# Attention, layer normalisation, and mixture of experts with a shared expert

A Trainium2 kernel in Tile, and a series of changes to it. Each change is traced through the code, then its result is given.

The kernel projects two sequences of 1024 tokens, runs attention in 32 units of block and head group, normalises into `x1_d`, routes each token to six of 32 experts, and adds a shared expert and the routed experts into `acc_d` before a last normalisation. Inside `tc.manual_schedule` every engine runs its instructions in the order in which the Python code traces them; `background`, `events` and `stream` interleave generators into the attention loop, and a yield only decides what is traced next. Most SBUF tiles share two tags, `s4` with 39 slots of 4 KiB and `s2` with 18 slots of 2 KiB, and matmuls write PSUM banks of the tags `sc`, `mx`, `o` and `m`. Semaphores for reads and writes of tiles and DRAM tensors are generated from the tracked accesses, and a tile's first write waits until a slot of its tag has been released by all readers of an earlier tile. A wait for a slot is harmless if the releasing work is traced earlier, and closes a circle if that work is queued behind the wait.

## The inputs

The reference program's inputs, by name, type and shape:

~~~text
L0_attn_hidden_state: float32 [2, 1024, 512]
L0_attn_Wq: float32 [512, 512]
L0_attn_bq: float32 [512]
L0_attn_Wk: float32 [512, 128]
L0_attn_bk: float32 [128]
L0_attn_Wv: float32 [512, 128]
L0_attn_bv: float32 [128]
L0_attn_Wo: float32 [512, 512]
L0_attn_bo: float32 [512]
L0_ffn_gate_w: float32 [32, 512]
L0_ffn_w_gate_up: float32 [32, 512, 704]
L0_ffn_w_down: float32 [32, 352, 512]
L0_ffn_ws_gate_up: float32 [512, 1408]
L0_ffn_ws_down: float32 [704, 512]
~~~

## The kernel

This version passes the check below.

~~~python
from collections import defaultdict
from contextlib import ExitStack
import concourse.bass as bass
import concourse.tile as tile
from concourse import mybir
from concourse.bass import ds, ts
from concourse.masks import make_identity, make_upper_triangular
from concourse._compat import with_exitstack
F32 = mybir.dt.float32
F32R = mybir.dt.float32r
F16 = mybir.dt.float16
BF16 = mybir.dt.bfloat16
I32 = mybir.dt.int32
U32 = mybir.dt.uint32
AF = mybir.ActivationFunctionType
ALU = mybir.AluOpType
AX = mybir.AxisListType
PSUM = bass.MemoryType.PSUM
DRAM = bass.MemoryType.DRAM
ENGINES = {getattr(mybir.EngineType, n) for n in ("PE", "SP", "Activation", "DVE", "Pool")}
P = 128
NB, S, D = 2, 1024, 512
T = NB * S
NT = T // P
KC = D // P
NH, NG, HD = 32, 8, 16
TB = 512
NBLK, BT = T // TB, TB // P
E, K, C, I = 32, 6, 96, 352
GR, EG, TG = 8, 4, 3
SH = 2 * I
NSF = 6
SCALE = 16.0
EPS = 1e-5
XW = D + E
NROW = T + C
EL = 5
LEAD = 12
@with_exitstack
def attention_moe_kernel(ctx: ExitStack, tc: tile.TileContext, a: dict):
    nc = tc.nc
    const = ctx.enter_context(tc.tile_pool(name="const", bufs=1))
    mem = ctx.enter_context(tc.tile_pool(name="mem", bufs=1))
    sp = ctx.enter_context(tc.tile_pool(name="sp", bufs=3))
    dram = ctx.enter_context(tc.tile_pool(name="dram", bufs=1, space=DRAM))
    psum = ctx.enter_context(tc.tile_pool(name="psum", bufs=1, space=PSUM))
    def s4(shape, dtype, name):
        return mem.tile(shape, dtype, tag="s4", bufs=NS4, name=name)
    def s2(shape, dtype, name):
        return mem.tile(shape, dtype, tag="s2", bufs=NS2, name=name)
    turns = []
    def bank(tag, shape, name, dtype=F32):
        if tag == "m" and turns:
            turns.append(turns.pop(0))
            tag = turns[0]
        return psum.tile(shape, dtype, tag=tag, bufs={"sc": 3, "mx": 3, "o": 1, "m": 1}[tag], name=name)
    def fixed_tile(name, shape, dtype=F32):
        return const.tile(shape, dtype, tag=name, name=name)
    def dtile(name, shape, dtype=F32):
        return dram.tile(shape, dtype, tag=name, name=name)
    x1_d = dtile("x1_d", [NROW, XW])
    acc_d = dtile("acc_d", [NROW, D])
    x1T_d = [dtile(f"x1T_d{k}", [P, KC, TB]) for k in range(NBLK)]
    qd = [[dtile(f"qd{k}_{c}", [3, P, TB], BF16) for c in range(KC)] for k in range(NBLK)]
    kd = [dtile(f"kd{b}", [3, P, S], BF16) for b in range(NB)]
    od = [dtile(f"od{i}", [P, TB]) for i in range(4)]
    rd = [dtile(f"rd{i}", [4, TB]) for i in range(4)]
    wsrc = a["wqkv"].rearrange("(c p) n -> p c n", p=P)
    xsrc = a["xT"].rearrange("(c p) t -> p c t", p=P)
    def fetch_pairs(name, src):
        tiles = []
        for h in range(2):
            st = s4([P, 2, 512], F32, f"{name}{h}")
            nc.sync.dma_start(out=st, in_=src[:, ts(h, 2), :])
            tiles.append(st)
        return [tiles[c // 2][:, c % 2, :] for c in range(KC)]
    st_kv = s4([P, KC, 2 * P], F32, "st_kv")
    nc.sync.dma_start(out=st_kv, in_=wsrc[:, :, 0 : 2 * P])
    st_x = {k: fetch_pairs(f"st_x{k}", xsrc[:, :, ts(k, TB)]) for k in range(2)}
    st_q = fetch_pairs("st_q", wsrc[:, :, 2 * P :])
    b_sb = fixed_tile("b_sb", [P, 6])
    nc.sync.dma_start(out=b_sb, in_=a["bqkv"])
    bo_sb = fixed_tile("bo_sb", [P, D])
    nc.sync.dma_start(out=bo_sb, in_=a["bo"].broadcast_to([P, D]))
    gw_sb = fixed_tile("gw_sb", [P, KC, E])
    nc.sync.dma_start(out=gw_sb, in_=a["gwT"].rearrange("(c p) e -> p c e", p=P))
    ident = fixed_tile("ident", [P, P])
    make_identity(nc, ident)
    identb = fixed_tile("identb", [P, P], BF16)
    nc.vector.tensor_copy(identb, ident)
    estack = fixed_tile("estack", [P, E])
    nc.vector.tensor_reduce(estack, ident.rearrange("p (c e) -> p e c", e=E), AX.X, ALU.add)
    eps = fixed_tile("eps", [P, 1])
    nc.gpsimd.memset(eps, EPS)
    mhalf = fixed_tile("mhalf", [P, 1])
    nc.gpsimd.memset(mhalf, -0.5)
    V = []
    for b in range(NB):
        V.append([s4([P, 4, NG, 32], F32, f"v{b}_{h}") for h in range(2)])
        for h in range(2):
            nc.gpsimd.memset(V[b][h], 1.0)
    kpair = [s4([99, 2, S], BF16, f"kst{i}") for i in range(2)]
    for kp in kpair:
        nc.gpsimd.memset(kp[96:99, :, :], 1.0)
    def kst(u):
        return kpair[(u % 4) // 2][:, u % 2, :]
    def split(pair, src, how="av"):
        hi, lo = pair
        if how[0] == "a":
            nc.scalar.copy(hi, src)
        elif how[0] == "v":
            nc.vector.tensor_copy(hi, src)
        else:
            nc.gpsimd.tensor_scalar(hi, src, 1.0, 0.0, ALU.mult, ALU.add)
        (nc.vector if how[1] == "v" else nc.gpsimd).tensor_tensor(lo, src, hi.bitcast(F32), ALU.subtract)
    def pair(name, n=512, rows=P):
        t = (s4 if n > 256 else s2)([P, 2, n], F32R, name)
        return t[:rows, 0, :], t[:rows, 1, :]
    def products(ps, weights, data):
        n = len(weights)
        k = 0
        for (wh, wl), (dh, dl) in zip(weights, data):
            for l, r in ((wh, dh), (wl, dh), (wh, dl)):
                nc.tensor.matmul(ps, lhsT=l, rhs=r, start=(k == 0), stop=(k == 3 * n - 1))
                k += 1
                yield 1
    def cut(p, cols):
        return p[0][:, cols], p[1][:, cols]
    wkv = [pair(f"wkv{c}", 256) for c in range(KC)]
    wq = [pair(f"wq{c}") for c in range(KC)]
    xs = {}
    def split_x(k, how):
        xs[k] = [pair(f"x{k}_{c}") for c in range(KC)]
        for c in range(KC):
            split(xs[k][c], st_x[k][c], how)
    def project_in(k, m, fast, tag="m"):
        w = [cut(wkv[c], ts(m, P)) if m < 2 else cut(wq[c], ts(m - 2, P)) for c in range(KC)]
        ps = bank(tag, [P, TB], f"pp{k}_{m}")
        yield from products(ps, w, xs[k])
        bias = b_sb[:, m : m + 1]
        if m == 1:
            vT = s2([P, TB], F32, f"vT{k}")
            nc.scalar.activation(vT, ps, AF.Identity, bias=bias)
            yield -1
            pt = bank(tag, [P, BT, P], f"pvt{k}")
            for i in range(BT):
                nc.tensor.transpose(pt[:, i, :], vT[:, ts(i, P)], ident)
                yield 1
            nc.scalar.copy(
                V[k // 2][k % 2][:, :, :, 0:HD], pt.rearrange("p i (g d) -> p i g d", d=HD)
            )
            return
        p3 = s4([P, 3, TB], BF16, f"p3_{k}_{m}")
        r = s2([P, TB], F32, f"r{k}_{m}")
        if fast:
            nc.scalar.activation(p3[:, 0, :], ps, AF.Identity, bias=bias)
            nc.vector.scalar_tensor_tensor(r, ps, bias, p3[:, 0, :], ALU.add, ALU.subtract)
        else:
            q = s2([P, TB], F32, f"q{k}_{m}")
            nc.scalar.activation(q, ps, AF.Identity, bias=bias)
            nc.gpsimd.tensor_scalar(p3[:, 0, :], q, 1.0, 0.0, ALU.mult, ALU.add)
            nc.gpsimd.tensor_tensor(r, q, p3[:, 0, :], ALU.subtract)
        nc.gpsimd.tensor_scalar(p3[:, 1, :], r, 1.0, 0.0, ALU.mult, ALU.add)
        nc.gpsimd.tensor_tensor(p3[:, 2, :], r, p3[:, 1, :], ALU.subtract)
        if not fast:
            yield -2
        dst = kd[k // 2][:, :, ts(k % 2, TB)] if m == 0 else qd[k][m - 2]
        nc.sync.dma_start(out=dst.rearrange("n p t -> p n t"), in_=p3)
    units = [(k, g) for k in range(NBLK) for g in range(NG)]
    NU = len(units)
    done = defaultdict(int)
    qst, maxima, o_ps, chunk, att, x1T, kept = {}, {}, {}, {}, {}, {}, {}
    def fetch_stacks(u):
        k, g = units[u]
        src = kd[k // 2][:, ds(g * HD, HD), :]
        for r0, n, p in ((0, 3, 0), (48, 2, 1), (80, 1, 2)):
            nc.sync.dma_start(
                out=kst(u)[r0 : r0 + n * HD, :], in_=src[p : p + 1].broadcast_to([n, HD, S])
            )
        q = s4([99, 4, TB], BF16, f"qst{u}")
        qst[u] = q
        src = qd[k][g // 2][:, ts(g % 2, 64), :]
        for r0, n in ((0, 3), (48, 2), (80, 1)):
            nc.sync.dma_start(
                out=q[r0 : r0 + n * HD, :, :].rearrange("r j t -> r (j t)"),
                in_=src[0:n].rearrange("n (d j) t -> n d (j t)", j=4),
            )
    def max_steps(u, i):
        if i == 0:
            maxima[u] = sp.tile([P, 4, BT, 2], F32, tag="mx", name=f"mx{u}")
        qt = i // 2
        for j in (2 * (i % 2), 2 * (i % 2) + 1):
            for h in range(2):
                ps = bank("mx", [P, 512], f"pm{u}_{i}_{j}_{h}")
                nc.tensor.matmul(
                    ps, lhsT=qst[u][0:96, j, ts(qt, P)], rhs=kst(u)[0:96, ts(h, 512)], start=True, stop=True
                )
                nc.vector.tensor_reduce(maxima[u][:, j, qt, h : h + 1], ps, AX.X, ALU.max)
                yield
    def max_place(u):
        neg = sp.tile([P, 16], F32, tag="neg", name=f"neg{u}")
        nc.vector.tensor_reduce(
            neg, maxima.pop(u).rearrange("p j q h -> p (j q) h"), AX.X, ALU.max, negate=True
        )
        n3 = sp.tile([P, 3, 16], BF16, tag="n3", name=f"n3_{u}")
        nc.gpsimd.tensor_scalar(n3[:, 0, :], neg, 1.0, 0.0, ALU.mult, ALU.add)
        r = sp.tile([P, 16], F32, tag="nr", name=f"nr{u}")
        nc.gpsimd.tensor_tensor(r, neg, n3[:, 0, :], ALU.subtract)
        nc.gpsimd.tensor_scalar(n3[:, 1, :], r, 1.0, 0.0, ALU.mult, ALU.add)
        nc.gpsimd.tensor_tensor(n3[:, 2, :], r, n3[:, 1, :], ALU.subtract)
        yield
        yield
        pt = bank("mx", [48, P], f"pn{u}", BF16)
        nc.tensor.transpose(pt, n3.rearrange("p n c -> p (n c)"), identb)
        nT = sp.tile([48, P], BF16, tag="nT", name=f"nT{u}")
        nc.scalar.copy(nT, pt)
        yield
        nc.sync.dma_start(out=qst[u][96:99, :, :].rearrange("n j (q t) -> n (j q) t", t=P), in_=nT)
    def scores(u, kt, j, es):
        ps = bank("sc", [P, 512], f"ps{u}_{kt}_{j}")
        nc.tensor.matmul(ps, lhsT=kst(u)[:, ts(kt, P)], rhs=qst[u][:, j, :], start=True, stop=True)
        if j % 2 == 0:
            es.append(s4([P, 2, 512], F32, f"e{u}_{kt}_{j}"))
        nc.scalar.activation(es[-1][:, j % 2, :], ps, AF.Exp, scale=1.0 / HD**0.5)
    def weigh(u, kt, es):
        k, g = units[u]
        if kt == 0:
            o_ps[u] = bank("o", [P, TB], f"po{u}")
        for j in range(4):
            nc.tensor.matmul(
                o_ps[u][32 * j : 32 * j + 32, :],
                lhsT=V[k // 2][kt // 4][:, kt % 4, g, :],
                rhs=es[j // 2][:, j % 2, :],
                start=(kt == 0),
                stop=(kt == 7),
            )
    def leave(u):
        k, g = units[u]
        c, s = g // 2, g % 2
        half = slice(64 * s, 64 * s + 64)
        o = s2([P, TB], F32, f"o{u}")
        nc.scalar.copy(o, o_ps.pop(u))
        yield
        o_d, r_d = od[u % 4], rd[u % 4]
        nc.sync.dma_start(out=o_d, in_=o)
        yield
        rows = o_d.rearrange("(j r) t -> j r t", r=32)
        den = sp.tile([P, 16], F32, tag="den", name=f"den{u}")
        nc.sync.dma_start(out=den, in_=rows[:, HD, :].rearrange("j (q t) -> j q t", t=16))
        if s == 0:
            chunk[k, c] = s2([P, TB], F32, f"un{k}_{c}"), s2([P, TB], F32, f"rec{k}_{c}")
        un, rec = chunk[k, c]
        nc.sync.dma_start(out=un[half, :], in_=rows[:, 0:HD, :])
        yield
        rden = sp.tile([P, 16], F32, tag="rden", name=f"rden{u}")
        nc.vector.reciprocal(rden, den)
        nc.sync.dma_start(out=r_d.rearrange("j (q t) -> (j q) t", t=16), in_=rden)
        yield
        nc.sync.dma_start(out=rec[half, :], in_=r_d.unsqueeze(1).broadcast_to([4, HD, TB]))
        yield
        if s:
            att[k, c] = pair(f"at{k}_{c}")
            t = s2([P, TB], F32, f"t{k}_{c}")
            nc.gpsimd.tensor_tensor(t, un, rec, ALU.mult)
            split(att[k, c], t, "pp")
            del chunk[k, c]
    wo = []
    def load_wo():
        st = fetch_pairs("st_wo", a["wo"].rearrange("(c p) n -> p c n", p=P))
        yield
        yield
        for c in range(KC):
            wo.append(pair(f"wo{c}"))
            split(wo[c], st[c], "ap")
            yield
    def stats(y, name):
        st = sp.tile([P, 6], F32, tag="st", name=f"st_{name}")
        nc.vector.bn_stats(st, y)
        mv = sp.tile([P, 2], F32, tag="mv", bufs=6, name=f"mv_{name}")
        nc.vector.bn_aggr(mv, st)
        s = sp.tile([P, 2], F32, tag="ns", bufs=6, name=f"ns_{name}")
        nc.gpsimd.tensor_tensor(s[:, 1:2], mv[:, 1:2], eps, ALU.add)
        nc.gpsimd.tensor_tensor(s[:, 0:1], s[:, 1:2], mhalf, ALU.pow)
        return mv[:, 0:1], s[:, 0:1]
    def project_out(k, i):
        t = BT * k + i
        xr = s2([P, D], F32, f"xr{t}")
        nc.sync.dma_start(out=xr, in_=a["x"][ts(t, P), :])
        yield -2
        nc.gpsimd.tensor_tensor(xr, xr, bo_sb, ALU.add)
        ps = bank("m", [P, D], f"pj{t}")
        yield from products(ps, [cut(att[k, c], ts(i, P)) for c in range(KC)], wo)
        y = s2([P, D], F32, f"y{t}")
        nc.vector.tensor_tensor(y, ps, xr, ALU.add)
        yield -1
        mean, rstd = stats(y, f"a{t}")
        yield -2
        nc.vector.tensor_scalar(y, y, mean, rstd, ALU.subtract, ALU.mult)
        yield -1
        nc.sync.dma_start(out=x1_d[ts(t, P), 0:D], in_=y)
        if i == 0:
            x1T[k] = [s4([P, 2, TB], F32, f"x1T{k}_{h}") for h in range(2)]
        ps = bank("m", [P, KC, P], f"px{t}")
        for c in range(KC):
            nc.tensor.transpose(ps[:, c, :], y[:, ts(c, P)], ident)
            yield 1
        for h in range(2):
            nc.scalar.copy(x1T[k][h][:, :, ts(i, P)], ps[:, ts(h, 2), :])
        done["x1T", k] += 1
    logits = fixed_tile("logits", [P, NT, E])
    def route(k):
        while done["x1T", k] < BT:
            yield -1
        for h in range(2):
            nc.sync.dma_start(out=x1T_d[k][:, ts(h, 2), :], in_=x1T[k][h])
        ps = bank("m", [P, TB], f"pr{k}")
        for c in range(KC):
            nc.tensor.matmul(
                ps[32 * c : 32 * c + 32, :],
                lhsT=gw_sb[:, c, :],
                rhs=x1T[k][c // 2][:, c % 2, :],
                start=True,
                stop=True,
            )
        l4 = s2([P, TB], F32, f"l4_{k}")
        nc.scalar.copy(l4, ps)
        yield 4
        yield -1
        pl = bank("m", [P, BT, E], f"pl{k}")
        for i in range(BT):
            nc.tensor.matmul(pl[:, i, :], lhsT=l4[:, ts(i, P)], rhs=estack, start=True, stop=True)
            yield 2
        nc.vector.tensor_copy(logits[:, ts(k, BT), :], pl)
        done["logits", k] = 1
    def integers(name, n, base=0, step=1, channel=0, dtype=F32):
        i = s2([P, n], I32, f"{name}_i")
        nc.gpsimd.iota(i, pattern=[[step, n]], base=base, channel_multiplier=channel)
        f = fixed_tile(name, [P, n], dtype)
        nc.gpsimd.tensor_copy(f, i)
        return f
    col_e = integers("col_e", E)
    col_c = integers("col_c", C, dtype=F16)
    tok1 = integers("tok1", NT, base=1, step=P, channel=1)
    spare_row = integers("spare_row", 1, base=T, channel=1)
    tri32 = s2([P, P], F32, "tri32")
    make_upper_triangular(nc, tri32, val=1.0, diag=False)
    tri = fixed_tile("tri", [P, P], BF16)
    nc.gpsimd.tensor_copy(tri, tri32)
    ones = fixed_tile("ones", [P, P], BF16)
    nc.gpsimd.memset(ones, 1.0)
    taken = fixed_tile("taken", [P, NT + 1, E], BF16)
    nc.gpsimd.memset(taken[:, 0, :], 0.0)
    ids = fixed_tile("ids", [C, E])
    nc.gpsimd.memset(ids, 0.0)
    rows = fixed_tile("rows", [C, E], I32)
    def choose(k):
        def small(name, shape, dtype=F32):
            return sp.tile([P] + shape, dtype, tag=name, bufs=1, name=f"{name}{k}")
        while not done["logits", k]:
            yield -1
        lg = logits[:, ts(k, BT), :]
        gs = small("gs", [BT, GR])
        nc.vector.tensor_reduce(
            gs.rearrange("p t g -> p (t g)"), lg.rearrange("p t (g e) -> p (t g) e", e=EG), AX.X, ALU.max
        )
        gv = small("gv", [BT, 8])
        gi = small("gi", [BT, 8], U32)
        for t in range(BT):
            nc.vector.max(gv[:, t, :], gs[:, t, :])
            nc.vector.max_index(gi[:, t, :], gv[:, t, :], gs[:, t, :])
        gif = small("gif", [BT, TG])
        nc.vector.tensor_copy(gif, gi[:, :, 0:TG])
        one_g = small("one_g", [BT, TG, GR])
        nc.vector.tensor_tensor(
            one_g.rearrange("p t k g -> p (t k) g"),
            col_e[:, :GR].unsqueeze(1).broadcast_to([P, BT * TG, GR]),
            gif.rearrange("p t k -> p (t k)").unsqueeze(2).broadcast_to([P, BT * TG, GR]),
            ALU.is_equal,
        )
        keep_g = small("keep_g", [BT, GR])
        nc.vector.tensor_reduce(keep_g, one_g.rearrange("p t k g -> p t g k"), AX.X, ALU.add)
        masked = small("masked", [BT, E])
        nc.vector.tensor_tensor(
            masked.rearrange("p t (g e) -> p (t g) e", e=EG),
            lg.rearrange("p t (g e) -> p (t g) e", e=EG),
            keep_g.rearrange("p t g -> p (t g)").unsqueeze(2).broadcast_to([P, BT * GR, EG]),
            ALU.mult,
        )
        nc.vector.tensor_scalar(masked, masked, 0.0, None, ALU.add)
        yield -1
        tv = small("tv", [BT, 8])
        ti = small("ti", [BT, 8], U32)
        for t in range(BT):
            nc.vector.max(tv[:, t, :], masked[:, t, :])
            nc.vector.max_index(ti[:, t, :], tv[:, t, :], masked[:, t, :])
        tif = small("tif", [BT, K])
        nc.vector.tensor_copy(tif, ti[:, :, 0:K])
        ex = small("ex", [BT, E])
        nc.vector.tensor_tensor(ex, masked, tv[:, :, 0:1].broadcast_to([P, BT, E]), ALU.subtract)
        hot = s2([P, BT * K, E], F16, f"hot{k}")
        nc.vector.tensor_tensor(
            hot,
            col_e.unsqueeze(1).broadcast_to([P, BT * K, E]),
            tif.rearrange("p t k -> p (t k)").unsqueeze(2).broadcast_to([P, BT * K, E]),
            ALU.is_equal,
        )
        yield -1
        nc.scalar.activation(ex, ex, AF.Exp)
        yield -1
        den = small("rt_den", [BT])
        nc.vector.tensor_reduce(den, ex, AX.X, ALU.add)
        nc.vector.reciprocal(den, den)
        nc.vector.tensor_scalar(den, den, SCALE, None, ALU.mult)
        nc.vector.tensor_tensor(ex, ex, den.unsqueeze(2).broadcast_to([P, BT, E]), ALU.mult)
        sel = small("sel", [BT, E], BF16)
        with nc.allow_low_precision("zeros and ones"):
            nc.vector.tensor_reduce(sel, hot.rearrange("p (t k) e -> p t e k", k=K), AX.X, ALU.add)
        for t in range(BT):
            n = BT * k + t
            nc.gpsimd.tensor_tensor(taken[:, n + 1, :], taken[:, n, :], sel[:, t, :], ALU.add)
        what = small("what", [BT * K, E], F16)
        for t in range(BT):
            n = BT * k + t
            nc.gpsimd.tensor_tensor(
                what[:, ts(t, K), :],
                hot[:, ts(t, K), :],
                tok1[:, n : n + 1].unsqueeze(2).broadcast_to([P, K, E]),
                ALU.mult,
            )
        yield -2
        nc.sync.dma_start(
            out=x1_d[ts(k, TB), D:XW].rearrange("(t p) e -> p t e", p=P), in_=ex
        )
        ps = bank("m", [P, BT, E], f"pos{k}")
        flat = ps.rearrange("p t e -> p (t e)")
        nc.tensor.matmul(flat, lhsT=tri, rhs=sel.rearrange("p t e -> p (t e)"), start=True, stop=False)
        nc.tensor.matmul(
            flat,
            lhsT=ones,
            rhs=taken[:, ts(k, BT), :].rearrange("p t e -> p (t e)"),
            start=False,
            stop=True,
        )
        yield 1
        yield -1
        pos = small("pos", [BT, E])
        nc.vector.tensor_copy(pos, ps)
        yield -1
        for t in range(BT):
            nc.gpsimd.tensor_tensor(
                hot[:, ts(t, K), :],
                hot[:, ts(t, K), :],
                pos[:, t : t + 1, :].broadcast_to([P, K, E]),
                ALU.mult,
            )
        yield -1
        slot = small("slot", [BT * K], F16)
        with nc.allow_low_precision("integers up to 2048"):
            nc.vector.tensor_reduce(slot, hot, AX.X, ALU.add)
        yield -1
        where = []
        for h in range(3):
            w = s2([P, BT * K // 3, C], F16, f"where{k}_{h}")
            nc.vector.tensor_tensor(
                w,
                col_c.unsqueeze(1).broadcast_to([P, BT * K // 3, C]),
                slot[:, ts(h, BT * K // 3)].unsqueeze(2).broadcast_to([P, BT * K // 3, C]),
                ALU.is_equal,
            )
            where.append(w)
            yield -1
        ps = bank("m", [P, E], f"ids{k}")
        n = BT * K
        for j in range(n):
            nc.tensor.matmul(
                ps[:C, :],
                lhsT=where[3 * j // n][:, j % (n // 3), :],
                rhs=what[:, j, :],
                start=(j == 0),
                stop=(j == n - 1),
            )
            yield 0.25
        nc.vector.tensor_tensor(ids, ids, ps[:C, :], ALU.add)
        if k == NBLK - 1:
            none = small("none", [E])
            nc.vector.tensor_scalar(none[:C], ids, 0.0, None, ALU.is_equal)
            nc.vector.tensor_scalar(none[:C], none[:C], spare_row[:C], None, ALU.mult)
            nc.vector.tensor_tensor(ids, ids, none[:C], ALU.add)
            nc.vector.tensor_scalar(ids, ids, -1.0, None, ALU.add)
            nc.vector.tensor_copy(rows, ids)
            done["rows"] = 1
    def choose_all():
        for k in range(NBLK):
            yield from choose(k)
    wsrc_gu = a["wsgu"].rearrange("(c p) n -> p c n", p=P)
    NF = SH * 2 // P
    wsg, wsd, hs, staged = {}, {}, {}, {}
    def shared_fetch(f):
        staged[f] = s2([P, KC, P], F32, f"st_sg{f}")
        nc.sync.dma_start(out=staged[f], in_=wsrc_gu[:, :, ts(f, P)])
    def shared_weights(f, how="av"):
        t = s4([P, 2, KC, P], F32R, f"wsg{f}")
        split((t[:, 0], t[:, 1]), staged.pop(f), how)
        wsg[f] = [(t[:, 0, c, :], t[:, 1, c, :]) for c in range(KC)]
    def chunk_rows(n):
        return slice(0, P) if n < NSF - 1 else slice(64, P)
    def shared_fetch_down(n):
        r = chunk_rows(n)
        staged["d", n] = s2([P, D], F32, f"st_sd{n}")
        nc.sync.dma_start(out=staged["d", n][r, :], in_=a["wsdn"][ds(n * P, r.stop - r.start), :])
    def shared_weights_down(n):
        r = chunk_rows(n)
        t = tuple(x[r, :] for x in pair(f"wsd{n}"))
        split(t, staged.pop(("d", n))[r, :], "av")
        wsd[n] = t
    def shared_fetch_data(k):
        st_x[k] = fetch_pairs(f"st_y{k}", x1T_d[k])
    def shared_up(k, n):
        if n < NSF - 1:
            pg, pu = bank("mx", [P, TB], f"sg{k}_{n}"), bank("mx", [P, TB], f"su{k}_{n}")
            yield from products(pg, wsg[2 * n], xs[k])
            yield from products(pu, wsg[2 * n + 1], xs[k])
            m0, m = 0, P
        else:
            pg = pu = bank("mx", [P, TB], f"sg{k}_{n}")
            yield from products(pg, wsg[2 * n], xs[k])
            m0, m = 64, 64
        sl = slice(m0, m0 + m)
        sg = s2([P, TB], F32, f"ss{k}_{n}")
        nc.scalar.activation(sg[sl, :], pg[0:m, :], AF.Silu)
        nc.vector.tensor_tensor(sg[sl, :], pu[sl, :], sg[sl, :], ALU.mult)
        h = tuple(x[sl, :] for x in pair(f"sh{k}_{n}"))
        split(h, sg[sl, :], "av")
        hs[k, n] = h
    def shared_residual(t):
        staged["y", t] = s2([P, D], F32, f"sy{t}")
        nc.scalar.dma_start(out=staged["y", t], in_=x1_d[ts(t, P), 0:D])
    def shared_down(k, i):
        t = BT * k + i
        ps = bank("sc", [P, D], f"sd{t}")
        yield from products(ps, [cut(hs[k, n], ts(i, P)) for n in range(NSF)], [wsd[n] for n in range(NSF)])
        y = staged.pop(("y", t))
        nc.vector.tensor_tensor(y, ps, y, ALU.add)
        nc.gpsimd.dma_start(out=acc_d[ts(t, P), :], in_=y)
    IC = (P, P, I - 2 * P)
    w1, w2, xg, xgT, he = {}, {}, {}, {}, {}
    def expert_load(e):
        src = a["wgu"][e].rearrange("(c p) n -> p c n", p=P)
        w1[e] = []
        for i, n in enumerate((2 * P, 2 * P, 2 * IC[2])):
            t = s4([P, KC, n], F32, f"w1_{e}_{i}")
            nc.sync.dma_start(out=t, in_=src[:, :, ds(2 * P * i, n)])
            w1[e].append(t)
        ta, tb = s4([P, 2, D], F32, f"w2a_{e}"), s2([P, D], F32, f"w2b_{e}")
        nc.sync.dma_start(out=ta, in_=a["wdn"][e, 0 : 2 * P, :].rearrange("(c p) n -> p c n", p=P))
        nc.sync.dma_start(out=tb[: IC[2], :], in_=a["wdn"][e, 2 * P : I, :])
        w2[e] = [ta[:, 0, :], ta[:, 1, :], tb[: IC[2], :]]
    def expert_gather(e):
        xg[e] = s4([C, XW], F32, f"xg{e}")
        nc.gpsimd.indirect_dma_start(
            out=xg[e],
            out_offset=None,
            in_=x1_d[:, :],
            in_offset=bass.IndirectOffsetOnAxis(ap=rows[:, e : e + 1], axis=0),
        )
    def expert_turn(e):
        ps = bank("m", [P, KC, C], f"pt{e}")
        for c in range(KC):
            nc.tensor.transpose(ps[:, c, :], xg[e][:, ts(c, P)], ident[:C, :C])
        xgT[e] = s2([P, KC, C], F32, f"xgT{e}")
        nc.scalar.copy(xgT[e], ps)
    def expert_weights(e):
        w = []
        for n in range(3):
            p = tuple(x[: IC[n], :] for x in pair(f"w2s{e}_{n}"))
            split(p, w2[e][n], ("av", "av", "ap")[n])
            w.append(p)
        w2[e] = w
    def expert_up(e, between=None):
        pg, pu = bank("sc", [P, 3, C], f"pg{e}"), bank("sc", [P, 3, C], f"pu{e}")
        for ps, i in ((pg, 0), (pu, 1)):
            if i and between:
                between()
            for n, m in enumerate(IC):
                for c in range(KC):
                    w = w1[e][i][:, c, ts(n, P)] if n < 2 else w1[e][2][:, c, ds(i * m, m)]
                    nc.tensor.matmul(ps[:m, n, :], lhsT=w, rhs=xgT[e][:, c, :], start=(c == 0), stop=(c == KC - 1))
        sg = s2([P, 3, C], F32, f"se{e}")
        t = s4([P, 2, 3, C], F32R, f"he{e}")
        for m, n in ((P, slice(0, 2)), (IC[2], slice(2, 3))):
            nc.scalar.activation(sg[:m, n, :], pg[:m, n, :], AF.Silu)
            nc.vector.tensor_tensor(sg[:m, n, :], pu[:m, n, :], sg[:m, n, :], ALU.mult)
            split((t[:m, 0, n, :], t[:m, 1, n, :]), sg[:m, n, :], "vv")
        he[e] = [(t[:m, 0, n, :], t[:m, 1, n, :]) for n, m in enumerate(IC)]
    def expert_down(e):
        ps = bank("mx", [P, D], f"py{e}")
        for _ in products(ps[:C, :], he.pop(e), w2.pop(e)):
            pass
        y = s2([C, D], F32, f"ye{e}")
        nc.scalar.activation(y, ps[:C, :], AF.Copy, scale=xg[e][:, D + e : D + e + 1])
        nc.gpsimd.indirect_dma_start(
            out=acc_d[:, :],
            out_offset=bass.IndirectOffsetOnAxis(ap=rows[:, e : e + 1], axis=0),
            in_=y,
            in_offset=None,
            compute_op=ALU.add,
        )
    fixed = defaultdict(list)
    spare = []
    def begin(it, gen):
        fixed[it].append(gen)
    def plain(f, *args):
        f(*args)
        yield
    def more_x(k):
        st_x[k] = fetch_pairs(f"st_x{k}", xsrc[:, :, ts(k, TB)])
        yield
        yield
        xs[k] = []
        for c in range(KC):
            xs[k].append(pair(f"x{k}_{c}"))
            split(xs[k][c], st_x[k][c], "ap")
            if c % 2:
                yield
        done["x", k] = 1
    def later(k, m):
        while not done["x", k]:
            yield -1
        yield from project_in(k, m, False)
    for k, m in [(0, 4), (0, 5)] + [(1, m) for m in range(2, 6)]:
        spare.append([-LEAD, project_in(k, m, False)])
    for k in (2, 3):
        begin(-LEAD + 6 * (k - 2), more_x(k))
    for m, k in [(0, 2), (1, 2), (0, 3), (1, 3)] + [(m, k) for k in (2, 3) for m in range(2, 6)]:
        spare.append([-LEAD, later(k, m)])
    begin(60, load_wo())
    spare.append([8 * NU - LEAD, choose_all()])
    for u in range(NU):
        k, g = units[u]
        begin(8 * u + 9, leave(u))
        if g == NG - 1:
            for i in range(BT):
                spare.append([8 * u + 16 + i, project_out(k, i)])
            spare.append([8 * u + 24, route(k)])
        if u > 1:
            begin(8 * (u - 1) - LEAD - 1, plain(fetch_stacks, u))
    debt, active, free = [0.0], [], [-99]
    def background(it, budget):
        debt[0] = min(debt[0] + budget, 4)
        while debt[0] > 0:
            if active:
                task = active.pop()
            elif free[0] > it:
                return
            else:
                task = next((task for task in spare if task[0] <= it), None)
                if task is None:
                    return
            n = next(task[1], None)
            if n is None:
                spare.remove(task)
                free[0] = it if turns else it + 1
            elif n < 0:
                task[0] = it - n
                free[0] = it if turns else it + 1
            else:
                debt[0] -= n
                active.append(task)
    def events(it):
        for gen in fixed.pop(it, []):
            if next(gen, "end") != "end":
                fixed[it + 1].append(gen)
    zero = s4([C, XW], F32, "zero")
    nc.gpsimd.memset(zero, 0.0)
    def run(gen):
        for _ in gen:
            pass
    def stream():
        shared_fetch_data(0)
        for f in range(4):
            shared_fetch(f)
        yield
        yield
        yield
        split_x(0, "vv")
        for f in range(2):
            shared_weights(f, "vv")
        yield
        for f in range(2, 4):
            shared_weights(f, "vv")
        yield
        loaded = 0
        for k in range(NBLK + 1):
            for n in range(NSF):
                if k == 0:
                    for f in range(2 * n + 4, min(2 * n + 6, NF)):
                        shared_fetch(f)
                    if n == NSF - 1:
                        for i in range(3):
                            shared_fetch_down(i)
                if k < NBLK:
                    yield from shared_up(k, n)
                if k == 0:
                    for f in range(2 * n + 4, min(2 * n + 6, NF)):
                        shared_weights(f)
                if k == 1 and n < 2:
                    for i in range(3 * n, 3 * n + 3):
                        shared_weights_down(i)
                    if n == 0:
                        for i in range(3, 6):
                            shared_fetch_down(i)
                if k + 1 < NBLK:
                    if n == 3:
                        while not done["logits", k + 1]:
                            yield
                        shared_fetch_data(k + 1)
                    if n == 4:
                        split_x(k + 1, "av")
                if k == NBLK - 1:
                    while loaded < (0, 1, 2, 3, 4, 5)[n]:
                        expert_load(loaded)
                        loaded += 1
                if k and 1 <= n < NSF - 1:
                    shared_residual(BT * k - BT + n - 1)
                if k == NBLK and n == 2:
                    while not done["rows"]:
                        yield
                    for e in range(3):
                        expert_gather(e)
                    expert_weights(0)
                if k and n >= 2:
                    yield from shared_down(k - 1, n - 2)
    with tc.manual_schedule(engines=ENGINES):
        nc.sync.dma_start(out=x1_d[T:NROW, :], in_=zero)
        nc.sync.dma_start(out=acc_d[T:NROW, :], in_=zero[:, 0:D])
        for c in range(KC):
            split(wkv[c], st_kv[:, c, :])
        split_x(0, "av")
        run(project_in(0, 0, True, "sc"))
        run(project_in(0, 1, True, "sc"))
        split_x(1, "av")
        run(project_in(1, 0, True, "sc"))
        for c in range(KC):
            split(wq[c], st_q[c], "ap")
        run(project_in(0, 2, True, "sc"))
        fetch_stacks(0)
        fetch_stacks(1)
        run(project_in(1, 1, True, "sc"))
        run(project_in(0, 3, True, "sc"))
        turns.append("sc")
        before = None
        last = 8 * NU
        shared = stream()
        for it in range(-LEAD, last + 2):
            events(it)
            on = 0 <= it < last
            u, kt = divmod(it, 8)
            um, im = divmod(it + LEAD, 8)
            if im == 0 and 0 < um <= NU:
                begin(it, max_place(um - 1))
                events(it)
            steps = max_steps(um, im) if um < NU else iter(())
            if it == -1:
                turns.clear()
            es = []
            for j in range(4):
                if on:
                    scores(u, kt, j, es)
                next(steps, None)
                if j == 1:
                    background(it, 2.5 if on else 7)
            next(steps, None)
            if before is not None:
                weigh(*before)
            before = (u, kt, es) if on else None
            if um >= NU:
                next(shared)
        turns.extend("mo")
        count = 0
        for _ in shared:
            count += 1
            if count % 6 == 0:
                if count % 12 == 0:
                    it += 1
                    events(it)
                background(it, 4)
        while fixed or spare:
            it += 1
            events(it)
            background(it, 4)
        expert_turn(0)
        for e in range(E):
            if e + EL < E:
                expert_load(e + EL)
            if e + 3 < E:
                expert_gather(e + 3)
            if e + 1 < E:
                expert_weights(e + 1)
            if e == E - 1:
                expert_up(e, lambda: expert_down(e - 1))
            else:
                expert_up(e)
                expert_turn(e + 1)
                if e:
                    expert_down(e - 1)
        expert_down(E - 1)
        ys = []
        for t in range(0, NT, 2):
            y = s4([P, 2, D], F32, f"ly{t}")
            nc.sync.dma_start(out=y, in_=acc_d[ts(t // 2, 2 * P), :].rearrange("(t p) n -> p t n", p=P))
            ys.append(y)
        known = []
        for t in range(NT + 2):
            if t < NT:
                known.append(stats(ys[t // 2][:, t % 2, :], f"l{t}"))
            if t >= 2:
                y, (mean, rstd) = ys[t // 2 - 1], known[t - 2]
                shift = sp.tile([P, 1], F32, tag="sh", name=f"sh{t}")
                nc.vector.scalar_tensor_tensor(shift, mean, -1.0, rstd, ALU.mult, ALU.mult)
                nc.scalar.activation(y[:, t % 2, :], y[:, t % 2, :], AF.Identity, bias=shift, scale=rstd)
                if t % 2:
                    nc.sync.dma_start(
                        out=a["out"][ts(t // 2 - 1, 2 * P), :].rearrange("(t p) n -> p t n", p=P), in_=y
                    )
NS4, NS2 = 39, 18
def layout(inputs):
    import numpy as np
    def given(name):
        return np.asarray(inputs[name])
    x = given("L0_attn_hidden_state").reshape(T, D)
    def queries(w):
        return w.reshape(-1, 4, 2, 4, HD).transpose(0, 1, 2, 4, 3).reshape(-1, D)
    wq, bq = queries(given("L0_attn_Wq")), queries(given("L0_attn_bq"))
    wsgu = given("L0_ffn_ws_gate_up")
    order = np.concatenate(
        [np.arange(n * P, min(n * P + P, SH)) + i * SH for n in range(NSF) for i in range(2)]
    )
    cols = np.concatenate([np.arange(0, 2 * P), I + np.arange(0, 2 * P), np.arange(2 * P, I), I + np.arange(2 * P, I)])
    arrays = {
        "x": x,
        "xT": x.T,
        "wqkv": np.concatenate([given("L0_attn_Wk"), given("L0_attn_Wv"), wq], axis=1),
        "bqkv": np.concatenate([given("L0_attn_bk"), given("L0_attn_bv"), bq[0]]).reshape(6, P).T,
        "wo": given("L0_attn_Wo"),
        "bo": given("L0_attn_bo").reshape(1, D),
        "gwT": given("L0_ffn_gate_w").T,
        "wgu": given("L0_ffn_w_gate_up")[:, :, cols],
        "wdn": given("L0_ffn_w_down"),
        "wsgu": wsgu[:, order],
        "wsdn": given("L0_ffn_ws_down"),
    }
    return {f"in_{n}": np.ascontiguousarray(v) for n, v in arrays.items()}
def kernel(**inputs):
    import concourse.bacc as bacc
    from concourse.bass_utils import run_bass_kernel_spmd
    arrays = layout(inputs)
    nc = bacc.Bacc("TRN2", target_bir_lowering=False, num_devices=1)
    args = {
        n[3:]: nc.dram_tensor(n, v.shape, mybir.dt.from_np(v.dtype), kind="ExternalInput").ap()
        for n, v in arrays.items()
    }
    args["out"] = nc.dram_tensor("out_0", (T, D), F32, kind="ExternalOutput").ap()
    with tile.TileContext(nc) as tc:
        attention_moe_kernel(tc, args)
    r = run_bass_kernel_spmd(nc, [arrays], core_ids=[0])
    return r.results[0]["out_0"].reshape(NB, S, D)
~~~

## The check

Each version is built for the chip and then run in the instruction-level simulator with its race detector on. The run must end, and the outputs must be finite and agree with the reference within bounds. A version can fail by a data race (a PSUM bank conflict among them), a semaphore race, a deadlock, NaN or inf, wrong values, a read of memory that it has not written, or a refusal by the build. The simulator fills memory that was never written with NaN and refuses most reads of bytes that still belong to an earlier tile. Tile gives a tile its slot at its first write; tiles of one tag take their slots in the order in which the code first writes them, while other ready work may be reordered; a deadlock over slots is found when the kernel is built.

## Change 1, to the kernel above

~~~diff
--- before.py
+++ after.py
@@ -397,6 +397,13 @@
         nc.vector.tensor_copy(tif, ti[:, :, 0:K])
         ex = small("ex", [BT, E])
         nc.vector.tensor_tensor(ex, masked, tv[:, :, 0:1].broadcast_to([P, BT, E]), ALU.subtract)
+        nc.scalar.activation(ex, ex, AF.Exp)
+        yield -1
+        den = small("rt_den", [BT])
+        nc.vector.tensor_reduce(den, ex, AX.X, ALU.add)
+        nc.vector.reciprocal(den, den)
+        nc.vector.tensor_scalar(den, den, SCALE, None, ALU.mult)
+        nc.vector.tensor_tensor(ex, ex, den.unsqueeze(2).broadcast_to([P, BT, E]), ALU.mult)
         hot = s2([P, BT * K, E], F16, f"hot{k}")
         nc.vector.tensor_tensor(
             hot,
@@ -404,20 +411,12 @@
             tif.rearrange("p t k -> p (t k)").unsqueeze(2).broadcast_to([P, BT * K, E]),
             ALU.is_equal,
         )
-        yield -1
-        nc.scalar.activation(ex, ex, AF.Exp)
-        yield -1
-        den = small("rt_den", [BT])
-        nc.vector.tensor_reduce(den, ex, AX.X, ALU.add)
-        nc.vector.reciprocal(den, den)
-        nc.vector.tensor_scalar(den, den, SCALE, None, ALU.mult)
-        nc.vector.tensor_tensor(ex, ex, den.unsqueeze(2).broadcast_to([P, BT, E]), ALU.mult)
         sel = small("sel", [BT, E], BF16)
         with nc.allow_low_precision("zeros and ones"):
             nc.vector.tensor_reduce(sel, hot.rearrange("p (t k) e -> p t e k", k=K), AX.X, ALU.add)
         for t in range(BT):
             n = BT * k + t
-            nc.gpsimd.tensor_tensor(taken[:, n + 1, :], taken[:, n, :], sel[:, t, :], ALU.add)
+            nc.vector.tensor_tensor(taken[:, n + 1, :], taken[:, n, :], sel[:, t, :], ALU.add)
         what = small("what", [BT * K, E], F16)
         for t in range(BT):
             n = BT * k + t
@@ -445,15 +444,13 @@
         yield -1
         pos = small("pos", [BT, E])
         nc.vector.tensor_copy(pos, ps)
-        yield -1
         for t in range(BT):
-            nc.gpsimd.tensor_tensor(
+            nc.vector.tensor_tensor(
                 hot[:, ts(t, K), :],
                 hot[:, ts(t, K), :],
                 pos[:, t : t + 1, :].broadcast_to([P, K, E]),
                 ALU.mult,
             )
-        yield -1
         slot = small("slot", [BT * K], F16)
         with nc.allow_low_precision("integers up to 2048"):
             nc.vector.tensor_reduce(slot, hot, AX.X, ALU.add)
@@ -468,7 +465,7 @@
                 ALU.is_equal,
             )
             where.append(w)
-            yield -1
+        yield -2
         ps = bank("m", [P, E], f"ids{k}")
         n = BT * K
         for j in range(n):
~~~

The change computes Exp and the normalisation of ex before hot is built, moves the taken sums and the product of hot with pos to nc.vector, and regroups the yields in choose. Two things are to be checked: whether hot and the three where tiles get s2 slots without waiting on work queued behind them, and whether what reads hot on nc.gpsimd before hot is multiplied by pos.

`s2` has 18 slots, and a slot returns when the last reader of its tile is done. When `choose` writes `hot` or a `where` tile for blocks 0 to 2, these tiles can have untraced readers: four of `project_out`, one `xr` or `y` per task (before it = 264 three of `leave` instead), four staged `st_sg` or `st_sd`, and two `sy`. With `hot` and three `where` tiles that is 14. For block 3 the first two groups are gone: at most 2 + 4 = 6. No first write needs a slot from work queued behind it, even with three `where` tiles in a row.

`what` is built by four products on nc.gpsimd that read `hot`, and `sel` is reduced from `hot` on nc.vector. Both are traced before the product with `pos`, which overwrites `hot` on nc.vector. Write after read across engines is a tracked dependence, so that product waits for the `what` instructions. Those wait for `hot` and for the previous block's readers of the single `what` buffer, all traced earlier. `what` holds token numbers and `slot` holds positions.

Verdict: it passes the check.

Result: the version passed the check.

## Change 2, to the kernel above

~~~diff
--- before.py
+++ after.py
@@ -717,7 +717,7 @@
                     if n == 4:
                         split_x(k + 1, "av")
                 if k == NBLK - 1:
-                    while loaded < (0, 1, 2, 3, 4, 5)[n]:
+                    while loaded < (0, 1, 2, 3, 4, 6)[n]:
                         expert_load(loaded)
                         loaded += 1
                 if k and 1 <= n < NSF - 1:
@@ -822,7 +822,7 @@
                     nc.sync.dma_start(
                         out=a["out"][ts(t // 2 - 1, 2 * P), :].rearrange("(t p) n -> p t n", p=P), in_=y
                     )
-NS4, NS2 = 39, 18
+NS4, NS2 = 36, 18
 def layout(inputs):
     import numpy as np
     def given(name):
~~~

The change has stream load experts up to number 5 ahead of the expert loop and lowers NS4 from 39 to 36. Two things are to be checked: whether the xg and w2s tiles get s4 slots without waiting on shared_down work queued behind expert_weights(0), and whether the loads from expert_load(e + EL) with EL at 5 fit those that stream has issued.

At `expert_weights(0)`, `s4` holds six `hs` of block 3, six `wsd`, 20 tiles of five experts and three `xg`: 35, and three `w2s` pairs exceed 36. `stream` reaches that only at k = 4. The first load of expert 5 has no reader, so its slots return after the DMA. An earlier shortage decides.

At k = 1, n = 1, 171 yields past the main loop (it = 271), `shared_weights_down` takes the sixth `wsd` pair. Held are eight `hs`, eleven `wsg`, four `xs[1]`, five `wsd`, four `att` of block 3 and four `wo`: 36. The first 28 have readers later in `stream`. At 271 the budget of 4 went to `ids` matmuls, so `project_out(3, 2)` and `(3, 3)` have traced no product.

`nc.scalar.copy(hi, src)` waits, and the `lo` subtraction on nc.vector waits for it. Queues being in order (the Trainium skill, "PSUM — Partial Sum Buffer"), the normalisation of `y` in `project_out(3, 0)` stands behind. TensorE stops at the transposes of that `y`, ahead of the products of `project_out(3, 3)`, the last readers of `att` and `wo`. No slot returns.

Verdict: it deadlocks.

Result: the version deadlocked.

~~~text
DeadlockException: Deadlock detected!
Tile wsd5_10668 (needed by I-10669, InstTensorCopy from kernel.py::110) is waiting for a slot of tag 's4' of pool 'mem' (bufs=36); all of that tag's slots are held by at3_0_8676, at3_1_9287, at3_2_9860, at3_3_10364, sh0_0_10216, sh0_1_10311, sh0_2_10375, sh0_3_10423, sh0_4_10476, sh0_5_10521, sh1_0_10586, sh1_1_10659, wo0_2985, wo1_3030, wo2_3065, wo3_3101, wsd0_10589, wsd1_10592, wsd2_10595, wsd3_10662, wsd4_10665, wsg0_9955, wsg10_10426, wsg1_9958, wsg2_9980, wsg3_9983, wsg4_10219, wsg5_10222, wsg6_10314, wsg7_10317, wsg8_10378, wsg9_10381, x1_0_10479, x1_1_10480, x1_2_10481, x1_3_10482.
If the tiles on a line above must be live at the same time, raise bufs= for their tag or give some of them another tag.
  line 863, in kernel: with tile.TileContext(nc) as tc:
~~~

## Change 3, on top of change 1

~~~diff
--- before.py
+++ after.py
@@ -426,7 +426,7 @@
                 tok1[:, n : n + 1].unsqueeze(2).broadcast_to([P, K, E]),
                 ALU.mult,
             )
-        yield -2
+        yield -6
         nc.sync.dma_start(
             out=x1_d[ts(k, TB), D:XW].rearrange("(t p) e -> p t e", p=P), in_=ex
         )
@@ -441,7 +441,6 @@
             stop=True,
         )
         yield 1
-        yield -1
         pos = small("pos", [BT, E])
         nc.vector.tensor_copy(pos, ps)
         for t in range(BT):
@@ -454,7 +453,6 @@
         slot = small("slot", [BT * K], F16)
         with nc.allow_low_precision("integers up to 2048"):
             nc.vector.tensor_reduce(slot, hot, AX.X, ALU.add)
-        yield -1
         where = []
         for h in range(3):
             w = s2([P, BT * K // 3, C], F16, f"where{k}_{h}")
~~~

The change lengthens the yield before the write of ex to x1_d from -2 to -6 and removes the yields before pos and before the where tiles. Two things are to be checked: whether the where tiles get s2 slots without waiting on work queued behind them on nc.vector, and whether the copy to pos, now traced sooner after the matmuls, still waits for the complete sums.

The three `where` tiles now follow `slot` on nc.vector without a yield. At that point the `s2` tiles with untraced readers are at most four `xr` or `y` of `project_out` (three of `leave` before it = 264), four staged `st_sg` or `st_sd`, and two `sy`; with `hot`, last read by the `slot` reduction just before, that is 11. Three `where` tiles make 14 of 18. In block 3 the count is at most `hot`, two `sy` and three `where`: 6. Every slot that they take is free or is released by work traced earlier, so nc.vector does not wait on its own later instructions.

Two matmuls write `flat`: `tri` with `start=True, stop=False`, then `ones` with `start=False, stop=True`. Both are traced before `yield 1`, and `nc.vector.tensor_copy(pos, ps)` after it. The copy reads the bank that both wrote, so the tracked dependence makes it wait for the completion of the second, which TensorE finishes after the first. A yield changes only what is traced in between. `yield -6` moves the DMA of `ex` later, yet still ahead of the next block's write to the single `ex` buffer.

Verdict: it passes the check.

Result: the version passed the check.

## Change 4, to the kernel above

~~~diff
--- before.py
+++ after.py
@@ -586,7 +586,7 @@
                     w = w1[e][i][:, c, ts(n, P)] if n < 2 else w1[e][2][:, c, ds(i * m, m)]
                     nc.tensor.matmul(ps[:m, n, :], lhsT=w, rhs=xgT[e][:, c, :], start=(c == 0), stop=(c == KC - 1))
         sg = s2([P, 3, C], F32, f"se{e}")
-        t = s4([P, 2, 3, C], F32R, f"he{e}")
+        t = mem.tile([P, 2, 3, C], F32R, tag="he", bufs=2, name=f"he{e}")
         for m, n in ((P, slice(0, 2)), (IC[2], slice(2, 3))):
             nc.scalar.activation(sg[:m, n, :], pg[:m, n, :], AF.Silu)
             nc.vector.tensor_tensor(sg[:m, n, :], pu[:m, n, :], sg[:m, n, :], ALU.mult)
~~~

The change moves the he tile of expert_up from the s4 slots to its own tag of two buffers in mem, with NS4 as before. Two things are to be checked: whether the pools with the two added he buffers fit in a partition of SBUF, and whether expert_down(e) is issued before expert_up(e + 2) first writes the buffer that he[e] held.

`he` has 2 × 3 × 96 floats, 2304 bytes per partition, so two buffers of its own tag add 4608 bytes, 4.5 KiB, to `mem`. NS4 stays at 39, and `mem` already holds 39 × 4 KiB + 18 × 2 KiB = 192 KiB. `const` takes about 7.7 KiB and `sp` about 7.5. The Trainium skill, "SBUF — State Buffer", puts the usable part of a partition at about 208 KiB, so the kernel above had less than 1 KiB spare. With 4.5 KiB more in `mem`, `sp`, the last of the SBUF pools to be opened, is left about 4 KiB for its 7.5. The pools do not fit.

In the expert loop, turn e + 1 traces `expert_up(e + 1)` and then `expert_down(e)`, and `expert_up(e + 2)` follows in the next turn. In the last turn `between` places `expert_down(30)` inside `expert_up(31)`, whose buffer was freed by `expert_down(29)` a turn before. Two buffers would suffice for the order, but the build ends at the allocation of `sp`.

Verdict: the build refuses it.

Result: the version was refused by the build.

~~~text
ValueError: Not enough space for pool "sp" with 7.46875 kb per partition, max_allocated=0 in MemoryType.SB. There was 3.65625 kb per partition left
  Pool allocated at kernel.py:44
  line 864, in kernel: attention_moe_kernel(tc, args)
~~~
